# A change to a kernel

A Trainium2 kernel in raw Bass. Each change is traced through the code before it is run; then its result is given, and at the end why.

## The inputs

From the reference program:

~~~python
kernel_name = 'mk_gnn_ffn_d1_gnn_r32_28a0b5'
~~~

The reference program's inputs, by name, type and shape:

~~~text
x: float32 [50000, 256]
src: int32 [50000]
dst: int32 [50000]
L0_gnn_W1_l: float32 [256, 256]
L0_gnn_b1: float32 [256]
L0_gnn_W1_r: float32 [256, 256]
L0_gnn_W2_l: float32 [256, 256]
L0_gnn_b2: float32 [256]
L0_gnn_W2_r: float32 [256, 256]
L0_ffn_attention_mask: float32 [8, 1, 1, 128]
L0_ffn_wr: float32 [256, 1]
L0_ffn_br: float32 [1]
L0_ffn_w1: float32 [256, 1024]
L0_ffn_b1: float32 [1024]
L0_ffn_w2: float32 [1024, 256]
L0_ffn_b2: float32 [256]
~~~

## The kernel

This version passes the check below. Parts that the changes do not touch are left out, as marked.

~~~python
import concourse.bass as bass
from concourse import mybir
from contextlib import ExitStack
def gnn_ffn_kernel(nc, x, src, dst, W1_l, b1, W1_r, W2_l, b2, W2_r, wr, br, F1, fb1, F2, fb2, out):
    fp32, f32r = mybir.dt.float32, mybir.dt.float32r
    i32, u32 = mybir.dt.int32, mybir.dt.uint32
    ALU, ACT, AX = mybir.AluOpType, mybir.ActivationFunctionType, mybir.AxisListType
    ds = bass.ds
    N, D = x.shape
    E = dst.shape[0]
    H = F1.shape[1]
    P = 128
    KD, KH = D // P, H // P
    R, TN = 125, 4
    GN = R * TN
    NG = N // GN
    NE, TE, EC = 100, 5, P
    NT = N // NE
    NC = N // R
    EPS = 1e-5
    KSEL = N // 2 - 1
    EB = E // R
    OCT = 8
    MAIN_TURNS = -(-KSEL // (R * TN)) - 3
    MAIN = MAIN_TURNS * TN
    MAIN_OCTS = -(-MAIN // OCT)
    REST_PAIR = (MAIN_TURNS - 3) // 2
    assert MAIN_TURNS % 2 == 1 and REST_PAIR == MAIN_OCTS - 2
    REST_OCTS = -(-(KSEL // NC + 1) * (NC - MAIN) // (R * OCT))
    OVER_OCTS = 6
    OVER = OVER_OCTS * OCT
    OVER_MAX = -(-(NC - MAIN) // OVER)
    FAR = 1.0e6
    HALF_BITS = 16
    DIGITS = HALF_BITS // 2
    rec = nc.dram_tensor("edge_records", [2 * E + 2 * EC, 4], fp32).ap()
    h_dram = nc.dram_tensor("hidden", [N, D], fp32).ap()
    rest_dram = nc.dram_tensor("rest_rows", [(REST_OCTS + 1) * OCT * R, 2], i32).ap()
    stat_dram = nc.dram_tensor("row_stats", [N, 4], fp32).ap()
    ctx = ExitStack()
    with ctx:
        def sb(name, shape, dt=fp32):
            return ctx.enter_context(nc.sbuf_tensor("sb_" + name, shape, dt))
        def sems(prefix, names):
            return {n: ctx.enter_context(nc.semaphore(prefix + n)) for n in names.split()}
        ident_w, ones = sb("ident", [P, P + 2]), sb("ones", [P, P])
        ident = ident_w[:, 1:P + 1]
        ones_r = sb("ones_r", [P, P], f32r)
        iota_n, tile_base = sb("iota_n", [P, GN]), sb("tile_base", [P, NT])
# ... lines 50 to 71 left out
        stat = sb("stat", [R, NC, 4])
        X4, G4 = sb("X", [P, 4, TN, D]), sb("G", [P, 4, TE, D])
        X, XN, G, GB = X4[:, 0:2], X4[:, 2:4], G4[:, 0:2], G4[:, 2:4]
        O = sb("O", [R, 2, TN, D])
        S = sb("S", [P, 2, TE, NE])
        idx = sb("idx", [P, 4, TE], u32)
        edge_at = sb("edge_at", [P, 2, TE])
        ST, MV = sb("ST", [P, 2, TN + TE, 6]), sb("MV", [P, 2, TN + TE, 2])
        RT, RR, RP, NMR = (sb(n, [P, 2, TN + TE]) for n in ("RT", "RR", "RP", "NMR"))
        own_shift = sb("own_shift", [R, 2, TN])
        wdot = sb("wdot", [R, 2, TN])
        U = sb("U", [P, 4 * 2 * KD * GN], f32r)
        part = 2 * KD * GN
        XTH, XTL, ATH, ATL = (U[:, n * part:(n + 1) * part].rearrange("p (s k n) -> p s k n", s=2, k=KD)
                              for n in range(4))
        HTH, HTL = (U[:, n * KH * GN:(n + 1) * KH * GN].rearrange("p (h n) -> p h n", h=KH) for n in range(2))
        CTH, CTL = sb("CTH", [P, KD, GN], f32r), sb("CTL", [P, KD, GN], f32r)
        GL = sb("GL", [P, 2, GN])
        BG, X2, YO, BB = X[0:R], XN[0:R], G[0:R, :, 0:TN, :], O
        SG = sb("SG", [R, 2, TN, 4])
# ... lines 92 to 110 left out
        CH_MAX = -(-E // EC)
# ... lines 112 to 119 left out
        WIDE = NC + 1
        def wides(t, n, dt=fp32):
            flat = t[0:R].rearrange("p s k d -> p (s k d)")
            return [flat[:, i * WIDE:i * WIDE + NC] for i in range(n)]
# ... lines 124 to 127 left out
        banks = [ctx.enter_context(nc.psum_tensor(f"ps_{i}", [P, 512], fp32)) for i in range(8)]
        q = sems("q_", "again w1r dst_in src_in turned pool_const bias_ld w_ld w_hi w_lo ends carries "
                       "rest_set rest_out fix_ok fix_ga place listed blk_last_ok blk_idx row_in lo_done lo_row rec_done rec_out dve_step waited")
        a = sems("a_", "x0 x1 x2 x3 rec0 rec1 rec2 rec3 st0 st1 ga0 ga1 ga2 ga3 idx stats aggr sqrt rstd nmr nme xn gn S T A D hi lo h")
        fix_names = "done free rec idx in step aggr sqrt op sums rows row_step row_aggr row_sqrt row_in T lo D res st landed"
        fa, fb = sems("fa_", fix_names), sems("fb_", fix_names)
        b = sems("b_", "h0 h1 x0 x1 ga0 ga1 st0 st1 idx S Sw T A D hi lo x1s stats aggr sqrt rstd nmr dot prod tab base")
        c = sems("c_", "step counted total cand octs over8 over rest_in stat_done stat_out max8 tab8 idx sidx g0 g1 sc0 sc1 "
                       "x2 T hiT loT h1 gelu hhi hlo m2a m2b y")
        ctx.enter_context(nc.allow_non_contiguous_dma(reason="a few columns of the set-up"))
        block = ctx.enter_context(nc.Block())
        def rows_of(t, g):
            return t.rearrange("(g k p) d -> g p k d", k=TN, p=R)[ds(g, 1)].rearrange("g p k d -> (g p) k d")
        SPREAD = 16 * (R // 16)
        def load_rows(eng, tile, rows, done):
            eng.dma_start(tile[0:SPREAD], rows[0:SPREAD]).then_inc(done, 16)
            eng.dma_start(tile[SPREAD:R], rows[SPREAD:R]).then_inc(done, 16)
        def store_rows(eng, rows, tile, done):
            eng.dma_start(rows[0:SPREAD], tile[0:SPREAD]).then_inc(done, 16)
            eng.dma_start(rows[SPREAD:R], tile[SPREAD:R]).then_inc(done, 16)
        def operand(e, n):
            own = (n < KD) == (e is b)
            return own, n % KD, n % KD + (0 if own else KD)
# ... lines 151 to 157 left out
        def _(sp):
# ... lines 159 to 169 left out
            def load_x(g, s4, first):
                if not first:
                    sp.wait_ge(a["T"], KD * (g - 3))
                load_rows(sp, X4[0:R, s4], rows_of(x, g), a[f"x{s4}"])
            def load_records(g, s4):
                _, starts = nc.values_load_multi_w_load_instructions(lo_row[0:1, ds(TE * g, TE)], engines=[mybir.EngineType.SP],
                                                                     min_val=0, max_val=E)
                for j, start in enumerate(starts):
                    sp.dma_start(edge_tab[:, ds(TE * g + j, 1), :].rearrange("p a w -> p (a w)"),
                                 rec[ds(start, EC), :]).then_inc(a[f"rec{s4}"], 16)
            def store_h(g, s):
                sp.wait_ge(a["h"], g + 1)
                store_rows(sp, rows_of(h_dram, g), O[:, s], a[f"st{s}"])
# ... lines 183 to 185 left out
            def next_records(g, s4):
                sp.wait_ge(a["idx"], g + 1)
                load_records(g + 4, s4)
# ... lines 189 to 216 left out
            def repair(f, second):
                if second:
                    num = sp.value_load(fix_num[0:1, 0:1], min_val=0, max_val=NG)
                else:
                    num = num_a
                with sp.If(num > 0):
                    if not second:
                        for s in range(2):
                            sp.wait_ge(b[f"x{s}"], 32)
                            sp.wait_ge(b[f"h{s}"], 32)
                    with sp.Fori(0, num) as k:
                        g = sp.value_load(fix_list[0:1, ds(k, 1)], min_val=0, max_val=NG - 1)
                        start = sp.value_load(fix_start[0:1, ds(g, 1)], min_val=0, max_val=E)
                        chunks = sp.value_load(fix_chunks[0:1, ds(g, 1)], min_val=1, max_val=CH_MAX)
                        before = sp.value_load(fix_before[0:1, ds(g, 1)], min_val=0, max_val=NG * CH_MAX)
                        sp.dma_start(X[0:R, 0], rows_of(x, g)).then_inc(f["rows"], 16)
                        sp.dma_start(XN[0:R, 0], rows_of(h_dram if second else x, g)).then_inc(f["rows"], 16)
                        with sp.Fori(0, chunks) as j:
                            sp.wait_ge(f["free"], before + j + 1)
                            sp.dma_start(fix_rec[:, :], rec[ds(start + EC * j, EC), :]).then_inc(f["rec"], 16)
                        sp.wait_ge(f["res"], k + 1)
                        sp.dma_start(rows_of(out if second else h_dram, g), O[:, 0]).then_inc(f["st"], 16)
                        sp.wait_ge(f["st"], 16 * k + 16)
                        sp.sem_inc(f["landed"], 1)
                    if not second:
                        for g in range(2):
                            load_rows(sp, X[0:R, g], rows_of(x, g), q["again"])
                            load_rows(sp, XN[0:R, g], rows_of(h_dram, g), q["again"])
                        sp.wait_ge(q["again"], 4 * 32)
                sp.sem_inc(f["done"], 1)
            repair(fa, False)
            def load_h(g, s, first):
                if not first:
                    sp.wait_ge(b["T"], 2 * g - 2)
                load_rows(sp, XN[0:R, s], rows_of(h_dram, g), b[f"h{s}"])
            def load_xb(g, s, first):
                if not first:
                    sp.wait_ge(b["base"], g - 1)
                    sp.wait_ge(b["dot"], g - 1)
                load_rows(sp, X[0:R, s], rows_of(x, g), b[f"x{s}"])
            def store_base(g, s):
                sp.wait_ge(b["base"], g + 1)
                store_rows(sp, rows_of(out, g), O[:, s], b[f"st{s}"])
# ... lines 260 to 292 left out
        def _(pool):
            gp = nc.gpsimd
            def wait_apart(done, count):
                pool.wait_ge(done, count)
                gp.tensor_tensor(pool_scrap[:, :], ones[0:1, 0:1], ones[0:1, 0:1], ALU.mult)
            def iota(t, pattern, base, mult):
                return gp.iota(t, pattern, base=base, channel_multiplier=mult, allow_small_or_imprecise_dtypes=True)
# ... lines 300 to 304 left out
            gp.affine_select(out=tri[:, :], in_=tri[:, :], compare_op=ALU.is_gt, fill=0.0, base=0,
                             pattern=[[1, R]], channel_multiplier=-1)
            gp.memset(ones[:, :], 1.0)
            iota(thr[:, :], [[NE, TN]], 0, NE * TN)
            iota(iota_n[:, :], [[1, GN]], 0, 0)
# ... lines 310 to 325 left out
            def fetch(out_t, table, offsets, done):
                for j in range(offsets.shape[1]):
                    gp.indirect_dma_start(out=out_t[:, j], out_offset=None, in_=table,
                                          in_offset=bass.IndirectOffsetOnAxis(ap=offsets[:, j:j + 1], axis=0),
                                          bounds_check=N - 1, oob_is_err=False).then_inc(done, 16)
            def edge_sources(g, s, done):
                gp.tensor_copy(idx[:, s, :], edge_tab[:, ds(TE * g, TE), 0].bitcast(i32)).then_inc(done, 1)
                wait_apart(done, g + 1)
            def gather_x(g, s4, turn, first):
                pool.wait_ge(a[f"rec{s4}"], 16 * TE * (turn + 1))
                if not first:
                    pool.wait_ge(a["A"], KD * (g - 3))
                edge_sources(g, s4, a["idx"])
                fetch(G4[:, s4], x, idx[:, s4], a[f"ga{s4}"])
# ... lines 340 to 346 left out
            def repair(f, second):
                pool.wait_ge(q["fix_ok"], 1)
                num = pool.value_load(fix_num[0:1, 0:1], min_val=0, max_val=NG)
                with pool.If(num > 0):
                    with pool.Fori(0, num) as k:
                        g = pool.value_load(fix_list[0:1, ds(k, 1)], min_val=0, max_val=NG - 1)
                        chunks = pool.value_load(fix_chunks[0:1, ds(g, 1)], min_val=1, max_val=CH_MAX)
                        before = pool.value_load(fix_before[0:1, ds(g, 1)], min_val=0, max_val=NG * CH_MAX)
                        with pool.Fori(0, chunks) as j:
                            pool.wait_ge(f["rec"], 16 * (before + j) + 16)
                            pool.sem_inc(q["waited"], 1)
                            gp.tensor_copy(idx[:, 0, 0:1], fix_rec[:, 0:1].bitcast(i32)).then_inc(f["idx"], 1)
                            pool.wait_ge(f["idx"], before + j + 1)
                            pool.sem_inc(q["waited"], 1)
                            fetch((GB if second else G)[:, 0], h_dram if second else x, idx[:, 0, 0:1], q["fix_ga"])
                            pool.wait_ge(q["fix_ga"], 16)
                            gp.inc_swdge_sem([q["fix_ga"]], [16], mode="sub")
                            pool.sem_inc(f["in"], 1)
                pool.wait_ge(f["done"], 1)
            for s in range(2):
                pool.wait_ge(a[f"ga{2 + s}"], 16 * TE * (NG // 4))
                edge_sources(s, 2 + s, b["idx"])
            repair(fa, False)
            for s in range(2):
                pool.wait_ge(a[f"st{s}"], 32 * (NG // 2))
            def gather_h(g, s, first):
                if not first:
                    pool.wait_ge(b["A"], 2 * g - 2)
                    edge_sources(g, 2 + s, b["idx"])
                fetch(GB[:, s], h_dram, idx[:, 2 + s], b[f"ga{s}"])
# ... lines 377 to 382 left out
            def fetch_selected(n, s, octs_made, first=False, rest=False):
                pool.wait_ge(c["rest_in" if rest else "tab8"], 32 * octs_made if rest else octs_made)
                if not first:
                    pool.wait_ge(c["x2"], n - 1)
                gp.tensor_copy(ig[:, s, :], n_tab[:, ds(TN * n, TN)])
                gp.tensor_copy(iq[:, s, :], q_tab[:, ds(TN * n, TN)]).then_inc(c["idx"], 1)
                wait_apart(c["idx"], n + 1)
                fetch(SG[:, s], stat_dram, iq[:, s], c[f"g{s}"])
                fetch(BG[:, s], out, ig[:, s], c[f"g{s}"])
            def store_selected(n, s):
                pool.wait_ge(c["y"], 2 * n + 2)
                gp.tensor_copy(isc[:, s, :], n_tab[:, ds(TN * n, TN)]).then_inc(c["sidx"], 1)
                wait_apart(c["sidx"], n + 1)
                for k in range(TN):
                    gp.indirect_dma_start(out=out, out_offset=bass.IndirectOffsetOnAxis(ap=isc[:, s, k:k + 1], axis=0),
                                          in_=YO[:, s, k, :], in_offset=None,
                                          bounds_check=N - 1, oob_is_err=False).then_inc(c[f"sc{s}"], 16)
            def list_over(columns):
                for k in columns:
                    gp.indirect_dma_start(out=rest_dram, out_offset=bass.IndirectOffsetOnAxis(ap=over_at[:, k:k + 1], axis=0),
                                          in_=over_rows[:, k, :], in_offset=None,
                                          bounds_check=(REST_OCTS + 1) * OCT * R - 1, oob_is_err=False).then_inc(c["over"], 16)
            def pair(i):
                fetch_selected(2 * i + 3, 1, i + 2)
                store_selected(2 * i, 0)
                fetch_selected(2 * i + 4, 0, i + 3)
                store_selected(2 * i + 1, 1)
# ... lines 410 to 439 left out
        def _(dve):
            v = nc.vector
            taken = {}
            def after(ins, on):
                taken[on.name] = taken.get(on.name, 0) + 1
                ins.then_inc(on, 1)
                dve.wait_ge(on, taken[on.name])
            def weight_low(n):
                _, _, at, hi, lo = weights[n]
                dve.wait_ge(q["w_hi"], n + 1)
                after(v.tensor_tensor(lo[:, :, :].rearrange(flat), at, hi[:, :, :].rearrange(flat).bitcast(fp32),
                                      ALU.subtract), q["w_lo"])
# ... lines 452 to 465 left out
            dve.wait_ge(q["pool_const"], 2)
            v.tensor_scalar(blk_diag[:, :], ident[0:R, 0:R], dst_f[:, EB - 1:EB], None, ALU.mult)
            after(v.tensor_scalar(blk_ends[:, :], dst_f[:, 0:EB:EB - 1], 1.0, None, ALU.add), q["blk_last_ok"])
            v.tensor_tensor(goes_on[:, 1:EB], dst_f[:, 1:EB], dst_f[:, 0:EB - 1], ALU.is_equal)
# ... lines 470 to 518 left out
            for k in range(TN):
                v.tensor_scalar(wgb[k], wg[k].bitcast(i32), thr[:, k:k + 1], 0.0, ALU.is_lt, ALU.add,
                                accum_out=blk_cnt[:, k:k + 1])
            after(v.tensor_copy(lane_cnt[:, :], ones[0:R, 0:1]), st)
            after(v.scalar_tensor_tensor(lo_f[:, :], blk_f[:, :], float(EB), blk_cnt[:, :], ALU.mult, ALU.add), q["lo_done"])
            dve.wait_ge(q["turned"], 5)
# ... lines 525 to 527 left out
            dve.wait_ge(q["bias_ld"], 16 * 6)
            v.tensor_copy(ones_r[:, :], ones[:, :])
            v.tensor_scalar(bias_r[:, :, :].rearrange("p n d -> p (n d)"), iota_n[:, 0:1].broadcast_to([P, 1 * D]), 0.0, None, ALU.mult)
            after(v.tensor_copy(bias_hi[:, :, :], bias_in[:, :, :]), st)
            after(v.tensor_tensor(bias_h[:, :, :], bias_in[:, :, :], bias_hi[:, :, :].bitcast(fp32), ALU.subtract), st)
            after(v.tensor_scalar(bias_h[:, :, :], bias_h[:, :, :], ident[0:2, 1:2], None, ALU.mult), st)
            after(v.scalar_tensor_tensor(bias_r[0:2, :, :], bias_hi[:, :, :].bitcast(fp32), ident[0:2, 0:1], bias_h[:, :, :],
                                         ALU.mult, ALU.add), st)
            flag, first, number, chunk_f, listed, until, key = (t[:, :] for t in grp)
# ... lines 537 to 539 left out
            v.tensor_tensor(tile_cnt[:, :], bound[:, 1:NT + 1], bound[:, 0:NT], ALU.subtract)
            v.tensor_tensor(number, bound[:, TE:NT + 1:TE], bound[:, 0:NT:TE], ALU.subtract)
            v.tensor_scalar(first, bound[:, 0:NT:TE], ordered[:, 0:1], None, ALU.mult)
            after(v.tensor_scalar(unordered[:, :], ordered[:, :], -1.0, 1.0, ALU.mult, ALU.add), st)
            v.tensor_reduce(listed, tile_cnt[:, :].rearrange("p (g k) -> p g k", k=TE), AX.X, ALU.max)
            v.tensor_copy(fix_start[:, :], first)
            after(v.tensor_scalar(all_edges[:, :], unordered[:, :], float(E), None, ALU.mult), st)
# ... lines 547 to 552 left out
            v.tensor_reduce(fix_sum[:, :], flag, AX.X, ALU.add)
            v.tensor_tensor_scan(key, ones[0:1, 0:NG], flag, 0.0, ALU.mult, ALU.add)
            after(v.tensor_tensor(listed, chunk_f, flag, ALU.mult), st)
            v.tensor_tensor_scan(until, ones[0:1, 0:NG], listed, 0.0, ALU.mult, ALU.add)
            after(v.tensor_tensor(place[:, :], key, flag, ALU.mult), q["place"])
            v.tensor_tensor(number, until, listed, ALU.subtract)
# ... lines 559 to 568 left out
            def low_parts(g, s, e, blocks):
                for n in blocks:
                    own, d, bank = operand(e, n)
                    hi, lo = (XTH, XTL) if own else (ATH, ATL)
                    dve.wait_ge(e["hi"], 2 * KD * g + n + 1)
                    v.tensor_tensor(lo[:, s, d, :], banks[bank][:, 0:GN], hi[:, s, d, :].bitcast(fp32),
                                    ALU.subtract).then_inc(e["lo"], 1)
            def edge_ends(g, s, e, first):
                if not first:
                    dve.wait_ge(e["A"], KD * (g - 1))
                v.scalar_tensor_tensor(S[:, s], iota_n[:, :].rearrange("p (j n) -> p j n", j=TE), tile_base[:, ds(TE * g, 1)],
                                       edge_tab[:, ds(TE * g, TE), 1:2].broadcast_to([P, TE, NE]),
                                       ALU.add, ALU.is_equal).then_inc(e["S"], 1)
            def stats_a(g, s4, turn):
                s = s4 % 2
                dve.wait_ge(a[f"x{s4}"], 32 * (turn + 1))
                for k in range(TN):
                    v.bn_stats(ST[0:R, s, k, :], X4[0:R, s4, k, :])
                dve.wait_ge(a[f"ga{s4}"], 16 * TE * (turn + 1))
                for j in range(TE):
                    last = v.bn_stats(ST[:, s, TN + j, :], G4[:, s4, j, :])
                last.then_inc(a["stats"], 1)
                dve.wait_ge(a["stats"], g + 1)
                v.memset(dve_scrap[:, :], 0.0)
                for k in range(TN + TE):
                    rows = R if k < TN else P
                    last = v.bn_aggr(MV[0:rows, s, k, :], ST[0:rows, s, k, :])
                last.then_inc(a["aggr"], 1)
            def rstd_a(g, s):
                dve.wait_ge(a["sqrt"], g + 1)
                v.reciprocal(RR[:, s, :], RT[:, s, :]).then_inc(a["rstd"], 1)
                dve.wait_ge(a["rstd"], g + 1)
                v.scalar_tensor_tensor(NMR[:, s, :], MV[:, s, :, 0], -1.0, RR[:, s, :], ALU.mult, ALU.mult).then_inc(a["nmr"], 1)
                number = edge_tab[:, ds(TE * g, TE), 2]
                v.tensor_tensor(RP[:, s, TN:], RR[:, s, TN:], number, ALU.mult)
                dve.wait_ge(a["nmr"], g + 1)
                v.tensor_scalar(own_shift[:, s, :], NMR[0:R, s, 0:TN], 1.0, None, ALU.add)
                v.tensor_tensor(NMR[:, s, TN:], NMR[:, s, TN:], number, ALU.mult).then_inc(a["nme"], 1)
            def turn_a(g, s, next_s4=None, next_turn=None, first=False, last=False):
                if not last:
                    edge_ends(g + 1, 1 - s, a, first)
                    rstd_a(g + 1, 1 - s)
                low_parts(g, s, a, range(2 * KD))
                if next_s4 is not None:
                    stats_a(g + 3, next_s4, next_turn)
# ... lines 614 to 629 left out
            def counted(on, base, per):
                n = [0]
                def step_(ins):
                    n[0] += 1
                    assert n[0] <= per
                    ins.then_inc(on, 1)
                    dve.wait_ge(on, base + n[0])
                    dve.sem_inc(q["waited"], 1)
                return step_, n
            def repair(f, second):
                CHUNK_STEPS, ROW_STEPS = (4 if second else 7), (21 if second else 14)
                dve.wait_ge(q["fix_ok"], 1)
                num = dve.value_load(fix_num[0:1, 0:1], min_val=0, max_val=NG)
                with dve.If(num > 0):
                    with dve.Fori(0, num) as k:
# ... lines 645 to 649 left out
                        with dve.Fori(0, chunks) as j:
# ... lines 651 to 653 left out
                            if not second:
# ... lines 655 to 658 left out
                                chunk(v.tensor_scalar(GB[:, 0, 0, :], G[:, 0, 0, :], MV[:, 0, 0, 0:1], RR[:, 0, 0:1],
                                                      ALU.subtract, ALU.mult))
                            chunk(v.tensor_tensor(edge_at[:, 0, 0:1], fix_rec[:, 1:2], tile_base[:, ds(TE * g, 1)], ALU.subtract))
                            v.tensor_scalar(S[:, 0].rearrange("p k n -> p (k n)"), iota_n[:, :], edge_at[:, 0, 0:1], None,
                                            ALU.is_equal).then_inc(f["op"], 1)
# ... lines 664 to 675 left out
                        dve.sem_inc(q["waited"], 1)
                        def stats(aggr_done, sqrt_done, count):
                            for m in range(TN):
                                last = v.bn_stats(ST[0:R, 0, m, :], X[0:R, 0, m, :])
                            step_(last)
                            for m in range(TN):
                                last = v.bn_aggr(MV[0:R, 0, m, :], ST[0:R, 0, m, :])
                            last.then_inc(aggr_done, 1)
                            dve.wait_ge(sqrt_done, count)
                            step_(v.reciprocal(RR[0:R, 0, 0:TN], RT[0:R, 0, 0:TN]))
                        if not second:
# ... lines 687 to 738 left out
            def dots(s):
                for k in range(TN):
                    last = v.scalar_tensor_tensor(G[0:R, s, k, :], X[0:R, s, k, :], MV[0:R, s, k, 0:1], wr_row[:, :],
                                                  ALU.subtract, ALU.mult, accum_out=wdot[:, s, k:k + 1])
                return last
            def router_rows(g, s, then):
                v.tensor_scalar(RP[0:R, s, 0:TN], RR[0:R, s, 0:TN], 1.0, None, ALU.add)
                v.scalar_tensor_tensor(NMR[0:R, s, 0:TN], MV[0:R, s, 0:TN, 0], -1.0, RR[0:R, s, 0:TN], ALU.mult, ALU.mult)
                then(dots(s))
                then(v.tensor_tensor(wdot[:, s, :], wdot[:, s, :], RR[0:R, s, 0:TN], ALU.mult))
                v.tensor_copy(stat[:, ds(TN * g, TN), 0], MV[0:R, s, 0:TN, 0])
                v.tensor_copy(stat[:, ds(TN * g, TN), 1], RR[0:R, s, 0:TN])
                then(v.tensor_scalar(stat[:, ds(TN * g, TN), 2], wdot[:, s, :], br_col[:, 0:1], None, ALU.add))
# ... lines 752 to 767 left out
            def turn_b(g, s, turn, first, last=False):
                low_parts(g, s, b, range(KD))
                if not first:
                    x1_b(g - 2, s, turn - 1)
                low_parts(g, s, b, range(KD, 2 * KD))
                if first:
                    edge_ends(g + 2, s, b, False)
                else:
                    router_b(g - 2, s, not last)
# ... lines 777 to 856 left out
            def next_eight(m):
                v.max(m8[:, :], key).then_inc(c["max8"], 1)
                dve.wait_ge(c["max8"], 2 * m + 1)
                v.tensor_scalar(m8far[:, :], m8[:, :], 0.0, FAR, ALU.is_equal, ALU.mult)
                v.match_replace(key, m8[:, :], key, 0.0).then_inc(c["max8"], 1)
                dve.wait_ge(c["max8"], 2 * m + 2)
                v.tensor_scalar(n_tab[:, ds(OCT * m, OCT)], m8[:, :], float(-R), lane[:, 0:1], ALU.mult, ALU.add)
                v.scalar_tensor_tensor(q_tab[:, ds(OCT * m, OCT)], m8far[:, :], lane[:, 1:2], m8[:, :], ALU.add,
                                       ALU.subtract).then_inc(c["tab8"], 1)
                dve.wait_ge(c["tab8"], m + 1)
# ... lines 867 to 879 left out
            def norm_c(n, s, turn, first):
                dve.wait_ge(c[f"g{s}"], 2 * 16 * TN * (turn + 1))
                if not first:
                    dve.wait_ge(c["T"], KD * (n - 1))
                for k in range(TN):
                    last = v.tensor_scalar(X2[:, s, k, :], BG[:, s, k, :], SG[:, s, k, 0:1], SG[:, s, k, 1:2],
                                           ALU.subtract, ALU.mult)
                v.tensor_copy(w_sel[:, s, :], SG[:, s, :, 2])
                for k in range(TN):
                    last = v.scalar_tensor_tensor(BB[:, s, k, :], fb2_row[:, :], SG[:, s, k, 2:3], BG[:, s, k, :], ALU.mult, ALU.add)
                last.then_inc(c["x2"], 1)
            def low_c(n):
                for d in range(KD):
                    dve.wait_ge(c["hiT"], KD * n + d + 1)
                    v.tensor_tensor(CTL[:, d, :], banks[d][:, 0:GN], CTH[:, d, :].bitcast(fp32), ALU.subtract).then_inc(c["loT"], 1)
            def hidden_c(n, first):
                for h in range(KH):
                    dve.wait_ge(c["gelu"], KH * n + h + 1)
                    if not first and h == 0:
                        dve.wait_ge(c["m2b"], n)
                    v.tensor_copy(HTH[:, h, :], GL[:, h % 2, :]).then_inc(c["hhi"], 1)
                    dve.wait_ge(c["hhi"], KH * n + h + 1)
                    v.tensor_tensor(HTL[:, h, :], GL[:, h % 2, :], HTH[:, h, :].bitcast(fp32), ALU.subtract).then_inc(c["hlo"], 1)
            def result_c(n, s, turn, first, m):
                dve.wait_ge(c["m2a" if m == 0 else "m2b"], n + 1)
                if m == 0:
                    dve.wait_ge(c["x2"], n + 1)
                if not first and m == 0:
                    dve.wait_ge(c[f"sc{s}"], 16 * TN * turn)
                for k in (2 * m, 2 * m + 1):
                    last = v.scalar_tensor_tensor(YO[:, s, k, :], banks[6 + m][0:R, (k % 2) * D:(k % 2) * D + D],
                                                  w_sel[:, s, k:k + 1], BB[:, s, k, :], ALU.mult, ALU.add)
                last.then_inc(c["y"], 1)
            def turn_c(n, s, turn, first, last=False):
                hidden_c(n, first and s == 0)
                if not last:
                    norm_c(n + 1, 1 - s, turn + s, first and s == 0)
                result_c(n, s, turn, first, 0)
                if not last:
                    low_c(n + 1)
                result_c(n, s, turn, first, 1)
# ... lines 921 to 959 left out
        def _(act):
            s_ = nc.scalar
            def high_parts(g, s, e, first, blocks):
                for n in blocks:
                    own, d, bank = operand(e, n)
                    act.wait_ge(e["T" if own else "A"], KD * g + d + 1)
                    if not first and n == 0:
                        act.wait_ge(e["D"], g - 1)
                    s_.activation((XTH if own else ATH)[:, s, d, :], banks[bank][:, 0:GN], ACT.Copy).then_inc(e["hi"], 1)
            def sqrt_a(g, s):
                act.wait_ge(a["aggr"], g + 1)
                s_.activation(RT[:, s, :], MV[:, s, :, 1], ACT.Sqrt, bias=eps_col[:, 0:1]).then_inc(a["sqrt"], 1)
            def norm_rows(g, s4):
                s = s4 % 2
                act.wait_ge(a["nme"], g + 1)
                for k in range(TN):
                    rows = X4[0:R, s4, k, :]
                    last = s_.activation(rows, rows, ACT.Identity, bias=own_shift[:, s, k:k + 1], scale=RR[0:R, s, k:k + 1])
                last.then_inc(a["xn"], 1)
            def norm_edges(g, s4):
                s = s4 % 2
                act.wait_ge(a["nme"], g + 1)
                for j in range(TE):
                    rows = G4[:, s4, j, :]
                    last = s_.activation(rows, rows, ACT.Identity, bias=NMR[:, s, TN + j:TN + j + 1],
                                         scale=RP[:, s, TN + j:TN + j + 1])
                last.then_inc(a["gn"], 1)
            def relu_a(g, s, turn, first):
                act.wait_ge(a["D"], g + 1)
                if not first:
                    act.wait_ge(a[f"st{s}"], 32 * turn)
                for m in range(TN // 2):
                    last = s_.activation(O[:, s, 2 * m:2 * m + 2, :].rearrange("p k d -> p (k d)"),
                                         banks[4 + 2 * s + m][0:R, :], ACT.Relu)
                last.then_inc(a["h"], 1)
            def load_weight(n):
                w, k, at, _, _ = weights[n]
                if n >= len(convs):
                    act.wait_ge(q["w_lo"], n)
                act.dma_start(at.rearrange("p (k n) -> p k n", k=k), w.rearrange("(k p) n -> p k n", p=P)).then_inc(q["w_ld"], 16)
            def weight_high(n):
                _, _, at, hi, _ = weights[n]
                act.wait_ge(q["w_ld"], 16 * max(n + 1, len(convs)))
                if n == convs.index("w1r"):
                    act.wait_ge(q["w1r"], 2)
                s_.activation(hi[:, :, :].rearrange(flat), at, ACT.Copy).then_inc(q["w_hi"], 1)
            for n in range(len(convs)):
                load_weight(n)
            for n in range(len(convs)):
                weight_high(n)
            sqrt_a(0, 0)
            norm_edges(0, 0)
            norm_rows(0, 0)
            sqrt_a(1, 1)
            def turn_a(g, s4, turn, stage, last=False):
                s = s4 % 2
                high_parts(g, s, a, stage < 2, range(2 * KD))
                if not last or s4 < 2:
                    sqrt_a(g + 2, s)
                if not last or s4 < 3:
                    norm_edges(g + 1, (s4 + 1) % 4)
                    norm_rows(g + 1, (s4 + 1) % 4)
                if stage > 1:
                    relu_a(g - 2, s, turn - 1, stage < 4)
            F_1, F_2 = len(convs), len(convs) + 1
            for g in range(4):
                turn_a(g, g, g // 2, g)
                if g == 0:
                    load_weight(F_1)
                if g == 2:
                    weight_high(F_1)
            with act.Fori(1, NG // 4 - 1) as i:
                for n in range(4):
                    turn_a(4 * i + n, n, 2 * i + n // 2, 4)
            load_weight(F_2)
            for n in range(4):
                turn_a(NG - 4 + n, n, NG // 2 - 2 + n // 2, 4, True)
                if n == 1:
                    weight_high(F_2)
            for g in range(NG - 2, NG):
                relu_a(g, g % 2, g // 2, False)
            def repair(f, second):
                act.wait_ge(q["fix_ok"], 1)
                num = act.value_load(fix_num[0:1, 0:1], min_val=0, max_val=NG)
                with act.If(num > 0):
                    with act.Fori(0, num) as k:
                        if not second:
                            g = act.value_load(fix_list[0:1, ds(k, 1)], min_val=0, max_val=NG - 1)
                            chunks = act.value_load(fix_chunks[0:1, ds(g, 1)], min_val=1, max_val=CH_MAX)
                            before = act.value_load(fix_before[0:1, ds(g, 1)], min_val=0, max_val=NG * CH_MAX)
                            with act.Fori(0, chunks) as j:
                                act.wait_ge(f["aggr"], before + j + 1)
                                s_.activation(RT[:, 0, 0:1], MV[:, 0, 0, 1:2], ACT.Sqrt, bias=eps_col[:, 0:1]).then_inc(f["sqrt"], 1)
                        act.wait_ge(f["row_aggr"], k + 1)
                        s_.activation(RT[0:R, 0, 0:TN], MV[0:R, 0, 0:TN, 1], ACT.Sqrt,
                                      bias=eps_col[0:R, 0:1]).then_inc(f["row_sqrt"], 1)
                act.wait_ge(f["done"], 1)
            def base_b(g, s, turn, first):
                act.wait_ge(b["aggr"], g + 1)
                s_.activation(RT[0:R, s, 0:TN], MV[0:R, s, 0:TN, 1], ACT.Sqrt, bias=eps_col[0:R, 0:1]).then_inc(b["sqrt"], 1)
                act.wait_ge(b["nmr"], g + 1)
                if not first:
                    act.wait_ge(b[f"st{s}"], 32 * turn)
                for k in range(TN):
                    last = s_.activation(O[:, s, k, :], X[0:R, s, k, :], ACT.Identity, bias=NMR[0:R, s, k:k + 1],
                                         scale=RP[0:R, s, k:k + 1])
                last.then_inc(b["base"], 1)
            def edge_weights(g, s):
                act.wait_ge(b["S"], g + 1)
                for j in range(TE):
                    last = s_.activation(S[:, s, j, :], S[:, s, j, :], ACT.Copy, scale=edge_tab[:, ds(TE * g + j, 1), 2])
                last.then_inc(b["Sw"], 1)
            def turn_b(g, s, turn, stage, last=False):
                high_parts(g, s, b, stage < 2, range(2 * KD))
                if not last:
                    edge_weights(g + 1, 1 - s)
                if stage > 1:
                    base_b(g - 2, s, turn - 1, stage < 4)
            repair(fa, False)
            edge_weights(0, 0)
            for g in range(4):
                turn_b(g, g % 2, g // 2, g)
            with act.Fori(2, NG // 2 - 1) as i:
                turn_b(2 * i, 0, i, 4)
                turn_b(2 * i + 1, 1, i, 4)
            turn_b(NG - 2, 0, NG // 2 - 1, 4)
            turn_b(NG - 1, 1, NG // 2 - 1, 4, True)
            for s in range(2):
                base_b(NG - 2 + s, s, NG // 2 - 1, False)
            repair(fb, True)
            act.wait_ge(c["octs"], 1)
            pairs = act.value_load(oct_n[0:1, 0:1], min_val=REST_PAIR + 1, max_val=REST_PAIR + REST_OCTS)
            def high_c(n, first):
                for d in range(KD):
                    act.wait_ge(c["T"], KD * n + d + 1)
                    if not first and d == 0:
                        act.wait_ge(c["h1"], KH * n)
                    s_.activation(CTH[:, d, :], banks[d][:, 0:GN], ACT.Copy).then_inc(c["hiT"], 1)
            def turn_c(n, first, last=False):
                for h in range(KH):
                    act.wait_ge(c["h1"], KH * n + h + 1)
                    if not first or h >= 2:
                        act.wait_ge(c["hlo"], KH * n + h - 1)
                    s_.activation(GL[:, h % 2, :], banks[2 + h % 4][:, 0:GN], ACT.Gelu_apprx_tanh,
                                  bias=fb1_col[:, h:h + 1]).then_inc(c["gelu"], 1)
                if not last:
                    high_c(n + 1, False)
            high_c(0, True)
            turn_c(0, True)
            turn_c(1, False)
            with act.Fori(1, pairs + 1) as i:
                turn_c(2 * i, False)
                turn_c(2 * i + 1, False)
            turn_c(2 * pairs + 2, False, True)
        @block.tensor
        def _(pe):
            t = nc.tensor
            pe.wait_ge(q["pool_const"], 2)
            pe.wait_ge(q["blk_last_ok"], 1)
            t.matmul(banks[1][0:R, 0:1], ident_w[0:R, 0:R], blk_ends[:, 1:2], start=True, stop=True)
            t.matmul(banks[1][0:R, 1:2], ident_w[0:R, 2:R + 2], blk_ends[:, 0:1], start=True, stop=True).then_inc(q["turned"], 1)
            t.matmul(banks[0][0:R, 0:R], ones[0:R, 0:R], blk_diag[:, :], start=True, stop=True).then_inc(q["turned"], 1)
            pe.wait_ge(q["ends"], 1)
            for n in range(5):
                last = t.matmul(banks[2 + n // 4][0:1, R * (n % 4):R * (n % 4) + R], run_end[:, n:n + 1], ident[0:R, 0:R],
                                start=True, stop=True)
            last.then_inc(q["turned"], 1)
            pe.wait_ge(q["carries"], 1)
            for n in range(2):
                last = t.matmul(banks[4][0:R, n:n + 1], carry_row[:, n, :], ones[0:1, 0:1], start=True, stop=True)
            last.then_inc(q["turned"], 1)
            pe.wait_ge(q["w_ld"], 16 * len(convs))
            w1r_stage = weights[convs.index("w1r")][2]
            for k in range(KD):
                last = t.matmul(banks[3][:, 0:D], ones[:, :], w1r_stage[:, k * D:(k + 1) * D], start=(k == 0), stop=(k == KD - 1))
            last.then_inc(q["w1r"], 1)
            pe.wait_ge(q["lo_done"], 1)
            for k in range(TN):
                last = t.matmul(banks[5][0:1, R * k:R * k + R], lo_f[:, k:k + 1], ident[0:R, 0:R], start=True, stop=True)
            last.then_inc(q["turned"], 1)
            pe.wait_ge(q["place"], 1)
            t.matmul(banks[1][0:NG, 0:1], place[:, :], ones[0:1, 0:1], start=True, stop=True).then_inc(q["listed"], 1)
            pe.wait_ge(q["place"], 2)
            t.matmul(banks[2][0:1, 0:NG], lane[0:NG, 0:1], place_at, start=True, stop=True).then_inc(q["listed"], 1)
            pe.wait_ge(q["w_lo"], len(convs))
            def three(o, lh, ll, rh, rl, last, first=False):
                t.matmul(o, lh, rh, start=first, stop=False)
                t.matmul(o, lh, rl, start=False, stop=False)
                return t.matmul(o, ll, rh, start=False, stop=last)
            def transposes(rows, done):
                for d in range(KD):
                    for k in range(TN):
                        last = t.transpose(banks[d][:, R * k:R * k + R], rows[0:R, k, P * d:P * d + P], ident[0:R, 0:R])
                    last.then_inc(done, 1)
            def neighbours(edges, s, done):
                for d in range(KD):
                    for j in range(TE):
                        last = t.matmul(banks[KD + d][:, NE * j:NE * j + NE], edges[:, j, P * d:P * d + P], S[:, s, j, :],
                                        start=True, stop=True)
                    last.then_inc(done, 1)
            def dense(s, bias, wl, wr_, done):
                for k in range(TN):
                    o = banks[4 + 2 * s + k // 2][0:R, (k % 2) * D:(k % 2) * D + D]
                    if bias is not None:
                        t.matmul(o, ones_r[:, 0:R], bias_r[:, bias, :], start=True, stop=False)
                    for d in range(KD):
                        at = slice(R * k, R * k + R)
                        three(o, XTH[:, s, d, at], XTL[:, s, d, at], w_hi[wr_][:, d, :], w_lo[wr_][:, d, :], False,
                              bias is None and d == 0)
                        last = three(o, ATH[:, s, d, at], ATL[:, s, d, at], w_hi[wl][:, d, :], w_lo[wl][:, d, :], d == KD - 1)
                last.then_inc(done, 1)
            def inputs_a(g, s4, first):
                s = s4 % 2
                pe.wait_ge(a["gn"], g + 1)
                pe.wait_ge(a["S"], g + 1)
                if not first:
                    pe.wait_ge(a["lo"], 2 * KD * g - KD)
                neighbours(G4[:, s4], s, a["A"])
                pe.wait_ge(a["xn"], g + 1)
                if not first:
                    pe.wait_ge(a["lo"], 2 * KD * g)
                transposes(X4[:, s4], a["T"])
            def outputs_a(g, s, first):
                pe.wait_ge(a["lo"], 2 * KD * (g + 1))
                if not first:
                    pe.wait_ge(a["h"], g - 1)
                dense(s, None, "w1l", "w1r", a["D"])
            inputs_a(0, 0, True)
            for g in range(4):
                inputs_a(g + 1, (g + 1) % 4, False)
                outputs_a(g, g % 2, g < 2)
            with pe.Fori(1, NG // 4 - 1) as i:
                for n in range(4):
                    inputs_a(4 * i + (n + 1), (n + 1) % 4, False)
                    outputs_a(4 * i + n, n % 2, False)
            for n in range(4):
                if n < 3:
                    inputs_a(NG - 3 + n, n + 1, False)
                outputs_a(NG - 4 + n, n % 2, False)
            def inputs_b(g, s, turn, first):
                pe.wait_ge(b[f"h{s}"], 32 * (turn + 1))
                if not first:
                    pe.wait_ge(b["lo"], 2 * KD * g - KD)
                transposes(XN[:, s], b["T"])
                pe.wait_ge(b[f"ga{s}"], 16 * TE * (turn + 1))
                pe.wait_ge(b["Sw"], g + 1)
                if not first:
                    pe.wait_ge(b["lo"], 2 * KD * g)
                neighbours(GB[:, s], s, b["A"])
            def outputs_b(g, s, first):
                pe.wait_ge(b["lo"], 2 * KD * (g + 1))
                if not first:
                    pe.wait_ge(b["x1s"], g - 1)
                dense(s, 0, "w2l", "w2r", b["D"])
            def repair(f, second):
                pe.wait_ge(q["fix_ok"], 1)
                num = pe.value_load(fix_num[0:1, 0:1], min_val=0, max_val=NG)
                with pe.If(num > 0):
                    with pe.Fori(0, num) as k:
                        g = pe.value_load(fix_list[0:1, ds(k, 1)], min_val=0, max_val=NG - 1)
                        chunks = pe.value_load(fix_chunks[0:1, ds(g, 1)], min_val=1, max_val=CH_MAX)
                        before = pe.value_load(fix_before[0:1, ds(g, 1)], min_val=0, max_val=NG * CH_MAX)
                        with pe.Fori(0, chunks) as j:
                            pe.wait_ge(f["op"], before + j + 1)
                            for d in range(KD + 1):
                                rows = GB[:, 0, 0, P * d:P * d + P] if d < KD else ones[:, :]
                                last = t.matmul(banks[KD + d][:, 0:GN], rows, S[:, 0].rearrange("p k n -> p (k n)"),
                                                start=True, stop=True)
                            last.then_inc(f["sums"], 1)
                        pe.wait_ge(f["row_in"], k + 1)
                        transposes(XN[:, 0], f["T"])
                        pe.wait_ge(f["lo"], k + 1)
                        dense(0, 0 if second else None, "w2l" if second else "w1l", "w2r" if second else "w1r", f["D"])
                pe.wait_ge(f["done"], 1)
            pe.wait_ge(a["h"], NG)
            repair(fa, False)
            inputs_b(0, 0, 0, True)
            for g in range(2):
                inputs_b(g + 1, (g + 1) % 2, (g + 1) // 2, False)
                outputs_b(g, g % 2, True)
            with pe.Fori(1, NG // 2 - 1) as i:
                for s in range(2):
                    inputs_b(2 * i + s + 1, 1 - s, i + s, False)
                    outputs_b(2 * i + s, s, False)
            inputs_b(NG - 1, 1, NG // 2 - 1, False)
            outputs_b(NG - 2, 0, False)
            outputs_b(NG - 1, 1, False)
            pe.wait_ge(b["x1s"], NG)
            repair(fb, True)
            for level in range(2):
                with pe.Fori(0, DIGITS) as i:
                    pe.wait_ge(c["counted"], i + (DIGITS * level + 1))
                    t.matmul(banks[0][0:R, 0:3], ones[0:R, 0:R], lane_cnt3[:, :], start=True, stop=True).then_inc(c["total"], 1)
            ties = wgb[3]
            pe.wait_ge(c["counted"], 2 * DIGITS + 1)
            t.matmul(banks[0][0:R, 0:1], ones[0:R, 0:R], lane_cnt[:, :], start=True, stop=True)
            t.matmul(banks[1][0:R, 0:NC], tri[:, :], ties, start=True, stop=True)
            t.matmul(banks[2][0:R, 0:NC], ones[0:R, 0:R], ties, start=True, stop=True).then_inc(c["total"], 1)
            pe.wait_ge(c["counted"], 2 * DIGITS + 2)
            t.matmul(banks[7][0:1, 0:R], over_cnt[:, :], ident[0:R, 0:R], start=True, stop=True)
            t.matmul(banks[7][0:R, P:P + 1], tri[:, :], over_cnt[:, :], start=True, stop=True)
            t.matmul(banks[7][0:R, P + 1:P + 2], ones[0:R, 0:R], over_cnt[:, :], start=True, stop=True).then_inc(c["total"], 1)
            pe.wait_ge(q["w_lo"], len(weights))
            pe.wait_ge(c["octs"], 1)
            pairs = pe.value_load(oct_n[0:1, 0:1], min_val=REST_PAIR + 1, max_val=REST_PAIR + REST_OCTS)
            def rows_c(n, s, first):
                pe.wait_ge(c["x2"], n + 1)
                if not first:
                    pe.wait_ge(c["loT"], KD * n)
                transposes(X2[:, s], c["T"])
            def turn_c(n, s, first, last_turn=False):
                pe.wait_ge(c["loT"], KD * (n + 1))
                for h in range(KH):
                    if not first or h >= 4:
                        pe.wait_ge(c["gelu"], KH * n + h - 3)
                    o = banks[2 + h % 4][:, 0:GN]
                    for d in range(KD):
                        at = slice(P * h, P * h + P)
                        t.matmul(o, f1_hi[:, d, at], CTH[:, d, :], start=(d == 0), stop=False)
                        t.matmul(o, f1_hi[:, d, at], CTL[:, d, :], start=False, stop=False)
                        last = t.matmul(o, f1_lo[:, d, at], CTH[:, d, :], start=False, stop=(d == KD - 1))
                    last.then_inc(c["h1"], 1)
                for k in range(TN):
                    if k == TN - 1 and not last_turn:
                        rows_c(n + 1, 1 - s, False)
                    if not first and k % 2 == 0:
                        pe.wait_ge(c["y"], 2 * n - 1 + k // 2)
                    o = banks[6 + k // 2][0:R, (k % 2) * D:(k % 2) * D + D]
                    for h in range(KH):
                        if k == 0:
                            pe.wait_ge(c["hlo"], KH * n + h + 1)
                        at = slice(R * k, R * k + R)
                        last = three(o, HTH[:, h, at], HTL[:, h, at], f2_hi[:, h, :], f2_lo[:, h, :], h == KH - 1, h == 0)
                    if k % 2:
                        last.then_inc(c["m2a" if k == 1 else "m2b"], 1)
            rows_c(0, 0, True)
            turn_c(0, 0, True)
            turn_c(1, 1, False)
            with pe.Fori(1, pairs + 1) as i:
                for s in range(2):
                    turn_c(2 * i + s, s, False)
            turn_c(2 * pairs + 2, 0, False, True)
_INS = ["x", "src", "dst", "L0_gnn_W1_l", "L0_gnn_b1", "L0_gnn_W1_r", "L0_gnn_W2_l", "L0_gnn_b2", "L0_gnn_W2_r",
        "L0_ffn_wr", "L0_ffn_br", "L0_ffn_w1", "L0_ffn_b1", "L0_ffn_w2", "L0_ffn_b2"]
def kernel(**inputs):
    import numpy as np
    import concourse.bacc as bacc
    from concourse.bass_utils import run_bass_kernel_spmd
    nc = bacc.Bacc("TRN2", target_bir_lowering=False, num_devices=1)
    arrays, args = {}, []
    for name in _INS:
        a = np.ascontiguousarray(inputs[name])
        arrays["in_" + name] = a
        args.append(nc.dram_tensor("in_" + name, a.shape, mybir.dt.from_np(a.dtype), kind="ExternalInput").ap())
    n, d = inputs["x"].shape
    args.append(nc.dram_tensor("result", [n, d], mybir.dt.float32, kind="ExternalOutput").ap())
    gnn_ffn_kernel(nc, *args)
    r = run_bass_kernel_spmd(nc, [arrays], core_ids=[0])
    return r.results[0]["result"]
~~~

## The check

Each version is built for the chip and then run in the instruction-level simulator with its race detector on. The run must end, and the outputs must be finite and agree with the reference within bounds. A version can fail by a data race, a semaphore race, a deadlock, NaN or inf, wrong values, a read of memory that it has not written, or a refusal by the build. The simulator fills memory that was never written with NaN and refuses most reads of bytes that still belong to an earlier tile.

## Change 1, to the kernel above

~~~diff
--- before.py
+++ after.py
@@ -1168,6 +1168,9 @@
                               bias is None and d == 0)
                         last = three(o, ATH[:, s, d, at], ATL[:, s, d, at], w_hi[wl][:, d, :], w_lo[wl][:, d, :], d == KD - 1)
                 last.then_inc(done, 1)
+            def keep_going(count):
+                for _ in range(count):
+                    t.transpose(banks[7][:, 0:R], ones[0:R, :], ident[0:R, 0:R])
             def inputs_a(g, s4, first):
                 s = s4 % 2
                 pe.wait_ge(a["gn"], g + 1)
@@ -1184,6 +1187,8 @@
                 if not first:
                     pe.wait_ge(a["h"], g - 1)
                 dense(s, None, "w1l", "w1r", a["D"])
+            pe.wait_ge(a["ga0"], 16 * TE)
+            keep_going(24)
             inputs_a(0, 0, True)
             for g in range(4):
                 inputs_a(g + 1, (g + 1) % 4, False)
@@ -1233,6 +1238,7 @@
                 pe.wait_ge(f["done"], 1)
             pe.wait_ge(a["h"], NG)
             repair(fa, False)
+            keep_going(40)
             inputs_b(0, 0, 0, True)
             for g in range(2):
                 inputs_b(g + 1, (g + 1) % 2, (g + 1) // 2, False)
@@ -1292,6 +1298,8 @@
                         last = three(o, HTH[:, h, at], HTL[:, h, at], f2_hi[:, h, :], f2_lo[:, h, :], h == KH - 1, h == 0)
                     if k % 2:
                         last.then_inc(c["m2a" if k == 1 else "m2b"], 1)
+            pe.wait_ge(c["g0"], 2 * 16 * TN)
+            keep_going(16)
             rows_c(0, 0, True)
             turn_c(0, 0, True)
             turn_c(1, 1, False)
~~~

### Trace

1. The diff, hunk by hunk.
   - Hunk 1 adds `keep_going(count)`: PE transposes into `banks[7][:, 0:R]`, reading `ones[0:R, :]` and `ident[0:R, 0:R]`, with no increment.
   - Hunk 2 adds a PE wait `a["ga0"] >= 16*TE` (80) and 24 transposes before `inputs_a(0, 0, True)`.
   - Hunk 3 adds 40 transposes after `repair(fa, False)`.
   - Hunk 4 adds a PE wait `c["g0"] >= 2*16*TN` (128) and 16 transposes before `rows_c(0, 0, True)`.

2. Operands. The input is 125 partitions by 128 columns, the identity is 125 by 125, and the output is 128 partitions by 125 columns. The fp32 output spans 500 bytes of a 2048-byte bank. Both inputs are fp32 and start at partition 0. This is the shape of `t.transpose(banks[d][:, R * k:R * k + R], rows[0:R, k, ...], ident[0:R, 0:R])`. `ones` is filled by `gp.memset(ones[:, :], 1.0)`, and PE has passed `pe.wait_ge(q["pool_const"], 2)` and already reads `ones[:, :]` in the w1r product. Operands are legal and written.

3. Hunk 2, the wait. Who lifts `ga0`? `gather_x` through `fetch`, with five DMAs of 16, reaches 80 for g=0. The next user of slot 0 is g=4, behind `pool.wait_ge(a["A"], KD * (g - 3))`, that is A >= KD. `A` is raised by PE in `inputs_a(0,...)`, after the new wait. So 80 can only mean that all five first DMAs have landed. The gather itself waits on `rec0`, fed from the set-up; PE has already issued its set-up products, and the printed gather lines need nothing further from it. No cycle is seen.

4. Hunk 2, bank 7. Set-up products go to banks 0 to 5 only. Group 0 of `dense` writes banks 4 and 5; group 1 writes 6 and 7. The first printed reader of bank 7 is `relu_a(1, 1, ...)`, behind `act.wait_ge(a["D"], 2)`. PE matmuls complete in program order, as the Trainium skill's TensorE page says, so the dummies end before D reaches 2. Could their bits spoil the sum? `dense(s, None, ...)` has start set at d=0 for each k, so the first real product overwrites. The dummy data never reaches an output.

5. Hunk 3. Before it stands `pe.wait_ge(a["h"], NG)`. ACT's last `relu_a` on bank 7 is g=NG-1, and its increment is the NGth, so that read is over. `repair(fa)` calls `dense(0, ...)` on banks 4 and 5, and its sums use `banks[KD + d]` for d up to KD. With TN*R=500 columns and two D-wide results per 512-column bank, D is at most 256 and KD at most 2, so those are banks up to 4. The next write of bank 7 is `outputs_b(1, 1, ...)`, whose bias product has `start=True`; its consumer is released through `b["D"]`. No conflicting access appears.

6. Hunk 4, the wait. `fetch_selected(0, 0, ...)` issues four `stat_dram` and four `out` gathers on `g0`: 8*16=128. The next on `g0` is n=2, behind `pool.wait_ge(c["x2"], 1)`. DVE raises `x2` in `norm_c(0)` only after its own `g0` wait for 128. The ninth increment cannot mix in. Pool waits for `tab8`, raised by DVE's `next_eight`; every `c["total"]` product that the search needs has been issued by PE above this point. A hang does not follow from the printed lines.

7. Hunk 4, bank 7. Here the bank is occupied: `over_cnt` products write `banks[7][0:1, 0:R]`, `[0:R, P:P+1]` and `[0:R, P+1:P+2]`, then increment `total`. The dummies overwrite columns 0 to 124 and touch the same bank and quadrants as columns 128 and 129. Does DVE finish reading first? Previously the next bank 7 write was k=2 of `turn_c(0)`, behind `c["hlo"]`, deep in DVE's own turn 0. Now the orderings are `pe.wait_ge(c["octs"], 1)` and `g0`, which follows `tab8 >= 1`. The round count in `oct_n` plausibly comes from those products, so reads feeding it precede `octs`. The reads of the prefix column at P lie in left-out lines, and whether any follows both events cannot be seen. This stays open.

8. The middle and last trips of the c loop. Turn 0 writes bank 7 with h==0 start for k=2 and k=3, after the dummies on the same engine; `result_c` reads after `m2b`. Later trips are unchanged, with bank 7 guarded by `c["y"]`.

9. Weighing. No wait is circular, no semaphore threshold is ambiguous, and every dummy value is overwritten by a started group. The riskiest new access is hunk 4's write over the over-count results in bank 7; the printed line that closes it is `pe.wait_ge(c["octs"], 1)`, backed by the `g0` wait. Should a DVE read follow both, the first failure would be a data race. The forecast is a pass, with that reserve.

Verdict before the run: it passes the check (chance of passing: 75 in 100).

### Result

The version passed the check. It also gave the right result on a Trainium2 chip.

## Why change 1 passed

A near version failed with a semaphore race:

~~~text
SemaphoreRace: PE (I-10526) waits for semaphore $203 b_ga0 >= 16, which can be met by Pool (I-2064) (incremented it to 16) and also by Pool (I-2076) (incremented it to 80): on hardware the wait may pass after either.
~~~

From that version to this one:

~~~diff
--- before.py
+++ after.py
@@ -1239,6 +1239,5 @@
             pe.wait_ge(a["h"], NG)
             repair(fa, False)
-            pe.wait_ge(b["ga0"], 16)
-            keep_going(28)
+            keep_going(40)
             inputs_b(0, 0, 0, True)
             for g in range(2):
~~~

The easiest places to break are the new waits on semaphores fed by several gathers. `fetch` issues one indirect DMA per column, each adding 16, so `b["ga0"]` receives five increments, up to 16*TE = 80. The near version waited for 16. The message says that this wait can be met by the increment to 16 and by the one to 80, likely the first and the last of the five. The rule comes from the message. The DMA page agrees: DMAs in flight on one semaphore can fill each other's count, so a partial value names no particular transfer.

This version drops that wait. Before the 40 transposes stands only `pe.wait_ge(a["h"], NG)` and the repair. Its two remaining added waits ask for the whole count: `pe.wait_ge(a["ga0"], 16 * TE)` is 80 of five gathers, and `pe.wait_ge(c["g0"], 2 * 16 * TN)` is 128 of eight. The next gather on each is held back by `a["A"]` or `c["x2"]`, which need PE or DVE progress after these counts.

Bank 7 is safe in phases a and b: `a["h"]` covers ACT's last read, and `dense` begins with a started product. Before `rows_c`, the order against DVE's reads of `banks[7]` rests on left-out lines; the clean run supports it.

The trace in hindsight. The forecast was right. Steps 3 and 6 decided it: 5*16 = 80 and 8*16 = 128 are full counts, and the next increments wait on `a["A"]` >= KD and `c["x2"]` >= 1. Step 5 correctly orders the 40 transposes after ACT's last bank 7 read. Step 9 is false where it says that every dummy value is overwritten by a started group: the transposes write all 128 partitions of `banks[7][:, 0:R]`, while the later products write `[0:R]`, so partitions 125 to 127 keep dummy data. This is harmless, because the printed readers `relu_a` and `result_c` also take only `[0:R]`. Step 7 rested on left-out lines and a guess about `oct_n`; step 9 then named `c["octs"]` as the closing line although step 7 had left the point open. The clean simulator run settles that doubt for the checker, finding no race on bank 7; the right chip result agrees with it but proves no order.

To carry over. When adding a wait on a semaphore that several DMAs in flight raise, check that it asks for the sum of all of them and that the next increment cannot start before all of them have landed. When adding scratch writes to a PSUM bank, check the last reader before them and the started product after them.
